# A change to a kernel

A Trainium2 kernel in Tile for eight cores. Each change is traced through the code before it is run; then its result is given, and at the end why.

## The inputs

From the reference program:

~~~python
kernel_name = 'mk_macaron_d1_jaxref_r8_032874'
_drawn_inputs = setup_float32
def setup_float32(seed: int=0):
    np.random.seed(seed)
    _w = jnp.asarray
    def _L0_attn_setup():
        import jax, jax.numpy as jnp
        import numpy as np
        BATCH, SEQ, D_MODEL, N_HEADS, D_HEAD = (2, 256, 256, 16, 128)
        ATTN_SCALE = np.sqrt(D_HEAD).astype(np.float32)
        IGNORE = jnp.float32(-100000.0)
        key = jax.random.key(0)
        ks = jax.random.split(key, 5)
        init = 1.0 / np.sqrt(D_MODEL)
        return {'x': jax.random.normal(ks[0], (BATCH, SEQ, D_MODEL), jnp.float32), 'W_Q': jax.random.normal(ks[1], (N_HEADS, D_MODEL, D_HEAD), jnp.float32) * init, 'W_K': jax.random.normal(ks[2], (N_HEADS, D_MODEL, D_HEAD), jnp.float32) * init, 'W_V': jax.random.normal(ks[3], (N_HEADS, D_MODEL, D_HEAD), jnp.float32) * init, 'W_O': jax.random.normal(ks[4], (N_HEADS, D_HEAD, D_MODEL), jnp.float32) * init, 'b_Q': jnp.zeros((N_HEADS, D_HEAD), jnp.float32), 'b_K': jnp.zeros((N_HEADS, D_HEAD), jnp.float32), 'b_V': jnp.zeros((N_HEADS, D_HEAD), jnp.float32), 'b_O': jnp.zeros((D_MODEL,), jnp.float32)}
    _L0_attn_in = _L0_attn_setup()
    def _L0_ffn_setup():
        import jax, jax.numpy as jnp
        import numpy as np
        H = 256
        E = 8
        TOP_K = 2
        I_MOE = 176
        I_SH = 704
        BS, NT = (2, 64)
        key = jax.random.key(0)
        ks = jax.random.split(key, 7)
        s = lambda d: (1.0 / np.sqrt(d)).astype(np.float32)
        return {'hidden_states': jax.random.normal(ks[0], (BS, NT, H), jnp.float32), 'gate_w': jax.random.normal(ks[1], (E, H), jnp.float32) * s(H), 'w1': jax.random.normal(ks[2], (E, 2 * I_MOE, H), jnp.float32) * s(H), 'w2': jax.random.normal(ks[3], (E, H, I_MOE), jnp.float32) * s(I_MOE), 'shared_gate_up_w': jax.random.normal(ks[4], (2 * I_SH, H), jnp.float32) * s(H), 'shared_down_w': jax.random.normal(ks[5], (H, I_SH), jnp.float32) * s(I_SH), 'shared_gate_w': jax.random.normal(ks[6], (1, H), jnp.float32) * s(H)}
    _L0_ffn_in = _L0_ffn_setup()
    _d = {'L0_attn_x': _L0_attn_in['x'], 'L0_attn_W_Q': _L0_attn_in['W_Q'], 'L0_attn_W_K': _L0_attn_in['W_K'], 'L0_attn_W_V': _L0_attn_in['W_V'], 'L0_attn_W_O': _L0_attn_in['W_O'], 'L0_attn_b_Q': _L0_attn_in['b_Q'], 'L0_attn_b_K': _L0_attn_in['b_K'], 'L0_attn_b_V': _L0_attn_in['b_V'], 'L0_attn_b_O': _L0_attn_in['b_O'], 'L0_ffn_gate_w': _L0_ffn_in['gate_w'], 'L0_ffn_w1': _L0_ffn_in['w1'], 'L0_ffn_w2': _L0_ffn_in['w2'], 'L0_ffn_shared_gate_up_w': _L0_ffn_in['shared_gate_up_w'], 'L0_ffn_shared_down_w': _L0_ffn_in['shared_down_w'], 'L0_ffn_shared_gate_w': _L0_ffn_in['shared_gate_w']}
    _x0 = _d['L0_attn_x']
    _d['L0_attn_x'] = jax.random.normal(jax.random.fold_in(jax.random.key(0), 1), (4, 256, 256), dtype=_x0.dtype)
    del _x0
    return _d
def setup_float32(seed=0):
    import zlib
    import numpy as np
    out = dict(_drawn_inputs(seed))
    spreads = {'L0_attn_b_Q': (0.0, 0.1),
     'L0_attn_b_K': (0.0, 0.1),
     'L0_attn_b_V': (0.0, 0.1),
     'L0_attn_b_O': (0.0, 0.1)}
    factors = {}
    for name, (base, spread) in spreads.items():
        noise = np.random.default_rng([zlib.crc32(name.encode()), seed]).standard_normal(out[name].shape)
        drawn = base * np.exp(spread * noise) if base else spread * noise
        out[name] = jnp.asarray(drawn.astype(out[name].dtype))
    for name, factor in factors.items():
        out[name] = (out[name] * factor).astype(out[name].dtype)
    return out
def setup_inputs():
    return {k: jnp.asarray(v).astype(jnp.bfloat16) for k, v in setup_float32(0).items()}
~~~

## The kernel

This version passes the check below. Lines that stand in the diff are not repeated here, as marked.

~~~python
from concourse import mybir
import concourse.bass as bass
from concourse.libnrt import logical_to_physical_core_id, get_fabric, PhysicalAddress
BF = mybir.dt.bfloat16
F32 = mybir.dt.float32
ALU = mybir.AluOpType
AF = mybir.ActivationFunctionType
AX = mybir.AxisListType
NH = 8
SCALE = 1.0 / (128.0 ** 0.5)
EPS = 1e-5
def input_shard_spec():
    return {
        "L0_attn_x": (("core_a", "core_b"), None, None),
        "L0_attn_W_Q": ("hbm", None, None),
        "L0_attn_W_K": ("hbm", None, None),
        "L0_attn_W_V": ("hbm", None, None),
        "L0_attn_W_O": ("hbm", None, None),
        "L0_attn_b_Q": ("hbm", None),
        "L0_attn_b_K": ("hbm", None),
        "L0_attn_b_V": ("hbm", None),
        "L0_ffn_w1": ("hbm", None, None),
        "L0_ffn_w2": ("hbm", None, None),
        "L0_ffn_shared_down_w": (None, "hbm"),
    }
def phys_of(arm, r):
    return logical_to_physical_core_id(arm.logical - arm.logical % 8 + r) % 8
def mask_between(arm, src, dst):
    a = PhysicalAddress(arm.pa.node_id, arm.pa.rid, src)
    b = PhysicalAddress(arm.pa.node_id, arm.pa.rid, dst)
    return get_fabric().get_dma_mask(arm.pa.rid, int(a.se_id), arm.pa.rid, int(b.se_id))
def kernel(tc, ins, outs):
    nc = tc.nc
    out = outs[0]
    x_in = ins["L0_attn_x"]
    gate_w = ins["L0_ffn_gate_w"]
    gu_w = ins["L0_ffn_shared_gate_up_w"]
    POOL = [mybir.EngineType.Pool]
    with (
        tc.sbuf_pool(name="per", bufs=1) as per,
        tc.sbuf_pool(name="work", bufs=2) as work,
        tc.sbuf_pool(name="small", bufs=4) as small,
        tc.psum_pool(name="ps", bufs=1) as ps,
    ):
        def P(shape, dt, name):
            return per.tile(shape, dt, name=name)
# ... lines 47 to 66 stand in the diff
        sgn = P([88, 4, 256], BF, "sgn")
        sun = P([88, 4, 256], BF, "sun")
        w2n = P([128, 4, 2, 176], BF, "w2n")
        w2c = P([128, 2, 1056], BF, "w2c")
        wq = P([128, NH, 2, 128], BF, "wq")
        wk = P([128, NH, 2, 128], BF, "wk")
        wv = P([128, NH, 2, 128], BF, "wv")
        wo = P([128, NH, 256], BF, "wo")
        bqkv = P([24, 128], BF, "bqkv")
        bo = P([1, 256], BF, "bo")
        nc.sync.dma_start(out=x[:], in_=x_in[0].rearrange("(j p) d -> p j d", p=128))
        w1f = ins["L0_ffn_w1"].rearrange("e i h -> (e i) h").rearrange("(c p) h -> p c h", p=128)
        for g in range(3):
            nc.sync.dma_start(out=w1n[g][:], in_=w1f[:, 4 * g:min(4 * g + 4, 11), :])
        pid = nc.scalar.partition_id()
        par = pid % 2
        nc.scalar.dma_start(out=gwn[8:9, :], in_=ins["L0_ffn_shared_gate_w"][:, :])
        nc.scalar.dma_start(out=gwn[0:4, :], in_=gate_w[bass.ds(par * 4, 4), :])
        nc.scalar.dma_start(out=gwn[4:8, :], in_=gate_w[bass.ds(4 - par * 4, 4), :])
        nc.scalar.dma_start(out=sgn[:], in_=gu_w[bass.ds(par * 352, 352), :].rearrange("(c p) h -> p c h", p=88))
        nc.scalar.dma_start(out=sun[:], in_=gu_w[bass.ds(par * 352 + 704, 352), :].rearrange("(c p) h -> p c h", p=88))
        nc.sync.dma_start(out=w2n[:], in_=ins["L0_ffn_w2"].rearrange("e (p b) i -> p e b i", b=2))
        nc.sync.dma_start(out=w2c[:, :, 704:1056], in_=ins["L0_ffn_shared_down_w"].rearrange("(p b) i -> p b i", b=2))
        nc.sync.dma_start(out=wq[:], in_=ins["L0_attn_W_Q"].rearrange("h (p j) e -> p h j e", j=2))
        nc.sync.dma_start(out=wk[:], in_=ins["L0_attn_W_K"].rearrange("h (p j) e -> p h j e", j=2))
        for i, n in enumerate(("L0_attn_b_Q", "L0_attn_b_K", "L0_attn_b_V")):
            nc.sync.dma_start(out=bqkv[8 * i:8 * i + 8, :], in_=ins[n][:, :])
        nc.sync.dma_start(out=wv[:], in_=ins["L0_attn_W_V"].rearrange("h (p j) e -> p h j e", j=2))
        nc.sync.dma_start(out=wo[:], in_=ins["L0_attn_W_O"].rearrange("h e d -> e h d"))
        nc.sync.dma_start(out=bo[:], in_=ins["L0_attn_b_O"].rearrange("(a d) -> a d", a=1))
        CH = [128] * 8 + [32]
        w1T = P([128, 2, 1408], BF, "w1T")
        sT = P([128, 2, 2, 352], BF, "sT")
        w2T = P([128, 9, 256], BF, "w2T")
# ... lines 101 to 111 stand in the diff
                nc.scalar.copy(out=out_, in_=in_)
# ... lines 113 to 138 stand in the diff
                nc.tensor.transpose(tp[:, j * 16:j * 16 + 9], gwn[:, j::2], ident[0:9, 0:9])
            evac(gwT[:], tp[:, 0:32].rearrange("p (j c) -> p j c", j=2)[:, :, 0:9], "v")
        def prep_w1(g):
            n = 4 if g < 2 else 3
            tp = tp_tile()
            for c in range(n):
                for j in range(2):
                    nc.tensor.transpose(tp[:, j * 512 + c * 128:j * 512 + (c + 1) * 128], w1n[g][:, c, j::2], ident[:])
            for j in range(2):
                evac(w1T[:, j, g * 512:g * 512 + n * 128], tp[:, j * 512:j * 512 + n * 128], "va"[j])
        def prep_s(u):
            src = (sgn, sun)[u]
            tp = tp_tile()
# ... lines 152 to 158 stand in the diff
        def prep_w2(g):
            tp = tp_tile()
            ks = range(4 * g, min(4 * g + 4, 9))
            for n, k in enumerate(ks):
                for b in range(2):
# ... lines 164 to 170 stand in the diff
                nc.tensor.matmul(lg[:, 0:9], lhsT=xT[:, j, t * 128:(t + 1) * 128], rhs=gwT[:, j, :], start=(j == 0), stop=(j == 1))
            l = small.tile([128, 16], F32, name="l", tag="l")
            nc.vector.tensor_copy(out=l[:, 0:9], in_=lg[:, 0:9])
            top = small.tile([128, 8], F32, name="top", tag="top")
            nc.vector.max(out=top[:], in_=l[:, 0:8])
            nh = small.tile([128, 1], F32, name="nh", tag="nh")
            nc.vector.tensor_scalar(out=nh[:], in0=top[:, 0:1], scalar1=top[:, 1:2], scalar2=-0.5, op0=ALU.add, op1=ALU.mult)
            th = small.tile([128, 8], F32, name="th", tag="th")
            nc.scalar.activation(out=th[:, 0:4], in_=l[:, 0:4], func=AF.Tanh, bias=nh[:, 0:1], scale=1.0)
            nc.scalar.activation(out=th[:, 4:5], in_=l[:, 8:9], func=AF.Tanh, scale=0.5)
            mk = small.tile([128, 4], F32, name="mk", tag="mk")
            nc.vector.tensor_scalar(out=mk[:], in0=l[:, 0:4], scalar1=top[:, 1:2], scalar2=None, op0=ALU.is_ge)
            c = small.tile([128, 8], F32, name="c", tag="c")
            nc.vector.scalar_tensor_tensor(out=c[:, 0:4], in0=th[:, 0:4], scalar=1.0, in1=mk[:], op0=ALU.add, op1=ALU.mult)
            nc.vector.tensor_scalar(out=c[:, 4:5], in0=th[:, 4:5], scalar1=1.0, scalar2=None, op0=ALU.add)
            return c
        class FFN:
# ... lines 188 to 225 stand in the diff
                    nc.tensor.matmul(acc[:, 0:256], lhsT=self.hT[0:CH[k], k, :], rhs=w2T[0:CH[k], k, :],
                                     start=(n == 0), stop=(n == 8))
                return acc[:, 0:256].rearrange("t (b p) -> t p b", b=2)
        def nat(ap):
# ... lines 230 to 415 stand in the diff
~~~

## The check

Each version is built for the chip and then run in the instruction-level simulator with its race detector on. The run must end, and the outputs must be finite and agree with the reference within bounds. A version can fail by a data race, a semaphore race, a deadlock, NaN or inf, wrong values, a read of memory that it has not written, or a refusal by the build. The simulator fills memory that was never written with NaN and refuses most reads of bytes that still belong to an earlier tile. Tile gives a tile its slot at its first write; tiles of one tag take their slots in the order in which the code first writes them, while other ready work may be reordered; a deadlock over slots is found when the kernel is built.

## Change 1, to the kernel above

~~~diff
--- before.py
+++ after.py
@@ -47,20 +47,24 @@
         warm = P([128, 2], F32, "warm")
         nc.vector.memset(warm[:], 0.0)
         nc.scalar.activation(out=warm[:, 1:2], in_=warm[:, 0:1], func=AF.Silu)
+        wz = P([128, 512], BF, "wz")
+        nc.vector.memset(wz[:], 0.0)
+        gat = P([128, 8, 2, 256], BF, "gat")
+        nc.vector.memset(gat[:], 0.0)
+        hs_ = [P([128, 1152], BF, f"h{t}") for t in range(2)]
         ident = P([128, 128], BF, "ident")
-        cm = [P([128, 4, 128], BF, "cm0"), P([128, 2, 256], BF, "cm1")]
+        cm = P([128, 4, 128], BF, "cm")
         ones = P([1, 128], BF, "ones")
+        mhalf = P([128, 2], F32, "mhalf")
         nc.gpsimd.memset(ident[:], 0.0)
         nc.gpsimd.affine_select(out=ident[:], in_=ident[:], compare_op=ALU.not_equal, fill=1.0,
                                 base=0, pattern=[[-1, 128]], channel_multiplier=1)
-        for t in range(2):
-            K = 128 * (t + 1)
-            nc.gpsimd.memset(cm[t][:], 0.0)
-            nc.gpsimd.affine_select(out=cm[t][:], in_=cm[t][:], compare_op=ALU.is_ge, fill=-1e30,
-                                    base=K - 128, pattern=[[0, 512 // K], [-1, K]], channel_multiplier=1)
-        nc.gpsimd.memset(ones[:], 0.5)
-        mhalf = P([128, 1], F32, "mhalf")
         nc.gpsimd.memset(mhalf[:], -0.5)
+        def late_consts():
+            nc.gpsimd.memset(cm[:], 0.0)
+            nc.gpsimd.affine_select(out=cm[:], in_=cm[:], compare_op=ALU.is_ge, fill=-1e30,
+                                    base=0, pattern=[[0, 4], [-1, 128]], channel_multiplier=1)
+            nc.gpsimd.memset(ones[:], 0.5)
         x = P([128, 2, 256], BF, "x")
         w1n = [P([128, 4, 256], BF, "w1n0"), P([128, 4, 256], BF, "w1n1"), P([128, 3, 256], BF, "w1n2")]
         gwn = P([9, 256], BF, "gwn")
@@ -101,11 +105,7 @@
         gwT = P([128, 2, 9], BF, "gwT")
         bT = P([128, 24], F32, "bT")
         bqs = P([128, 8], F32, "bqs")
-        cnt = [0]
-        def evac(out_, in_, eng=None):
-            if eng is None:
-                eng = "v" if cnt[0] % 2 == 0 else "a"
-                cnt[0] += 1
+        def evac(out_, in_, eng):
             if eng == "v":
                 nc.vector.tensor_copy(out=out_, in_=in_)
             else:
@@ -113,26 +113,39 @@
         def tp_tile():
             return ps.tile([128, 1024], BF, name="tp", tag="tp", bufs=2)
         def mm_tile():
-            return ps.tile([128, 2, 512], F32, name="mm", tag="mm", bufs=2)
+            return ps.tile([128, 512], F32, name="mm", tag="mm", bufs=4)
         def acc_tile():
             return ps.tile([128, 512], F32, name="acc", tag="acc", bufs=2)
-        def ln(src, dst):
-            st = small.tile([128, 6], F32, name="st", tag="st")
-            mv = small.tile([128, 2], F32, name="mv", tag="mv")
-            rs = small.tile([128, 1], F32, name="rs", tag="rs")
-            nc.vector.bn_stats(out=st[:], in_=src)
-            nc.vector.bn_aggr(out=mv[:], in_=st[:])
-            nc.vector.tensor_scalar(out=mv[:, 1:2], in0=mv[:, 1:2], scalar1=EPS, scalar2=None, op0=ALU.add)
-            nc.gpsimd.tensor_tensor(out=rs[:], in0=mv[:, 1:2], in1=mhalf[:], op=ALU.pow)
-            nc.vector.tensor_scalar(out=dst, in0=src, scalar1=mv[:, 0:1], scalar2=rs[:, 0:1],
-                                    op0=ALU.subtract, op1=ALU.mult)
-        def ln_T(src, xT, t):
-            xn = work.tile([128, 256], BF, name="xn", tag="xn")
-            ln(src, xn[:])
-            tp = tp_tile()
-            for j in range(2):
-                nc.tensor.transpose(tp[:, j * 128:(j + 1) * 128], xn[:, j::2], ident[:])
-            evac(xT[:, :, t * 128:(t + 1) * 128], tp[:, 0:256].rearrange("p (j t) -> p j t", j=2), "v")
+        def warm_pe(n):
+            wt = acc_tile()
+            for _ in range(n):
+                nc.tensor.matmul(wt[:], lhsT=wz[:, 0:128], rhs=wz[:], start=True, stop=True)
+        class LN:
+            def __init__(self, srcs, xT, ts):
+                self.srcs, self.xT, self.ts, n = srcs, xT, ts, len(srcs)
+                self.mv = small.tile([128, n, 2], F32, name="mv", tag="mv")
+                self.rs = small.tile([128, n], F32, name="rs", tag="rs")
+            def stats(self):
+                n, mv = len(self.srcs), self.mv
+                for i, src in enumerate(self.srcs):
+                    st = small.tile([128, 6], F32, name="st", tag="st")
+                    nc.vector.bn_stats(out=st[:], in_=src)
+                    nc.vector.bn_aggr(out=mv[:, i, :], in_=st[:])
+                nc.vector.tensor_scalar(out=mv[:, :, 1], in0=mv[:, :, 1], scalar1=EPS, scalar2=None, op0=ALU.add)
+                nc.gpsimd.tensor_tensor(out=self.rs[:], in0=mv[:, :, 1], in1=mhalf[:, 0:n], op=ALU.pow)
+            def apply(self):
+                self.xn = []
+                for i, src in enumerate(self.srcs):
+                    xn = work.tile([128, 256], BF, name="xn", tag="xn", bufs=3)
+                    nc.vector.tensor_scalar(out=xn[:], in0=src, scalar1=self.mv[:, i, 0:1], scalar2=self.rs[:, i:i + 1],
+                                            op0=ALU.subtract, op1=ALU.mult)
+                    self.xn.append(xn)
+            def transpose(self):
+                for xn, t in zip(self.xn, self.ts):
+                    tp = tp_tile()
+                    for j in range(2):
+                        nc.tensor.transpose(tp[:, j * 128:(j + 1) * 128], xn[:, j::2], ident[:])
+                    evac(self.xT[:, :, t * 128:(t + 1) * 128], tp[:, 0:256].rearrange("p (j t) -> p j t", j=2), "v")
         def prep_gate():
             tp = tp_tile()
             for j in range(2):
@@ -152,7 +165,7 @@
             for c in range(4):
                 for j in range(2):
                     nc.tensor.transpose(tp[:, j * 352 + c * 88:j * 352 + (c + 1) * 88], src[:, c, j::2], ident[0:88, 0:88])
-            evac(sT[:, :, u, :], tp[:, 0:704].rearrange("p (j c) -> p j c", j=2), "va"[u])
+            evac(sT[:, :, u, :], tp[:, 0:704].rearrange("p (j c) -> p j c", j=2), "av"[u])
         def pack_w2():
             for e in range(4):
                 nc.gpsimd.tensor_copy(out=w2c[:, :, e * 176:(e + 1) * 176], in_=w2n[:, e, :, :])
@@ -164,7 +177,7 @@
                     nc.tensor.transpose(tp[0:CH[k], n * 256 + b * 128:n * 256 + (b + 1) * 128],
                                         w2c[:, b, k * 128:k * 128 + CH[k]], ident[:])
             m = len(ks)
-            evac(w2T[0:CH[ks[0]], ks[0]:ks[0] + m, :].rearrange("p c d -> p (c d)"), tp[0:CH[ks[0]], 0:m * 256], "vav"[g])
+            evac(w2T[0:CH[ks[0]], ks[0]:ks[0] + m, :].rearrange("p c d -> p (c d)"), tp[0:CH[ks[0]], 0:m * 256], "vaa"[g])
         def gating(xT, t):
             lg = ps.tile([128, 512], F32, name="lg", tag="acc", bufs=2)
             for j in range(2):
@@ -188,38 +201,41 @@
             def __init__(self, xT, t):
                 self.xT, self.t = xT, t
                 self.xt = [xT[:, j, t * 128:(t + 1) * 128] for j in range(2)]
-                self.h = work.tile([128, 1056], BF, name="h", tag="h")
+                self.h = hs_[t]
                 self.hT = work.tile([128, 9, 128], BF, name="hT", tag="hT")
             def gate(self):
                 self.c = gating(self.xT, self.t)
             def up(self, q):
-                mm = mm_tile()
+                mm = [mm_tile() for _ in range(2)]
                 for b in range(2):
                     for j in range(2):
-                        rhs = w1T[:, j, (2 * q + b) * 352:(2 * q + b + 1) * 352] if q < 2 else sT[:, j, b, :]
-                        nc.tensor.matmul(mm[:, b, 0:352], lhsT=self.xt[j], rhs=rhs, start=(j == 0), stop=(j == 1))
-                sg = work.tile([128, 2, 176], BF, name="sg", tag="sg")
-                h, c = self.h, self.c
+                        if q < 2:
+                            rhs = w1T[:, j, :].rearrange("p (e c) -> p e c", c=352)[:, 2 * q:2 * q + 2, b * 176:(b + 1) * 176]
+                            o = mm[b][:, 0:352].rearrange("p (e c) -> p e c", c=176)
+                        else:
+                            rhs, o = sT[:, j, b, :], mm[b][:, 0:352]
+                        nc.tensor.matmul(o, lhsT=self.xt[j], rhs=rhs, start=(j == 0), stop=(j == 1))
+                sg = work.tile([128, 352], BF, name="sg", tag="sg", bufs=3)
+                nc.scalar.activation(out=sg[:], in_=mm[0][:, 0:352], func=AF.Silu)
+                self.sg, self.u = sg, mm[1]
+            def mul(self, q):
+                h, c, sg, u = self.h, self.c, self.sg, self.u
                 if q < 2:
-                    nc.scalar.activation(out=sg[:], in_=mm[:, :, 0:176], func=AF.Silu)
                     for b in range(2):
                         e = 2 * q + b
-                        nc.vector.scalar_tensor_tensor(out=h[:, e * 176:(e + 1) * 176], in0=sg[:, b, :], scalar=c[:, e:e + 1],
-                                                       in1=mm[:, b, 176:352], op0=ALU.mult, op1=ALU.mult)
+                        nc.vector.scalar_tensor_tensor(out=h[:, e * 176:(e + 1) * 176], in0=sg[:, b * 176:(b + 1) * 176],
+                                                       scalar=c[:, e:e + 1], in1=u[:, b * 176:(b + 1) * 176],
+                                                       op0=ALU.mult, op1=ALU.mult)
                 else:
-                    sgf = sg[:].rearrange("p a b -> p (a b)")
-                    nc.scalar.activation(out=sgf, in_=mm[:, 0, 0:352], func=AF.Silu)
-                    nc.vector.scalar_tensor_tensor(out=h[:, 704:1056], in0=sgf, scalar=c[:, 4:5],
-                                                   in1=mm[:, 1, 0:352], op0=ALU.mult, op1=ALU.mult)
-            def tr(self, q):
+                    nc.vector.scalar_tensor_tensor(out=h[:, 704:1056], in0=sg[:], scalar=c[:, 4:5],
+                                                   in1=u[:, 0:352], op0=ALU.mult, op1=ALU.mult)
+            def tr(self, q, eng):
                 ks = (range(0, 2), range(2, 5), range(5, 9))[q]
                 tp = tp_tile()
                 for n, k in enumerate(ks):
-                    nc.tensor.transpose(tp[0:CH[k], n * 128:(n + 1) * 128], self.h[:, k * 128:k * 128 + CH[k]], ident[:])
-                m = 3 if q == 2 else len(ks)
-                evac(self.hT[:, ks[0]:ks[0] + m, :].rearrange("p c d -> p (c d)"), tp[:, 0:m * 128], "vva"[q])
-                if q == 2:
-                    evac(self.hT[0:32, 8, :], tp[0:32, 384:512], "v")
+                    nc.tensor.transpose(tp[:, n * 128:(n + 1) * 128], self.h[:, k * 128:(k + 1) * 128], ident[:])
+                m = len(ks)
+                evac(self.hT[:, ks[0]:ks[0] + m, :].rearrange("p c d -> p (c d)"), tp[:, 0:m * 128], eng)
             def down(self):
                 acc = acc_tile()
                 for n, k in enumerate(range(9)):
@@ -230,186 +246,267 @@
             return ap.rearrange("t (p b) -> t p b", b=2)
         rcv1 = P([128, 2, 256], BF, "rcv1")
         rcv2 = P([128, 2, 256], BF, "rcv2")
-        gat = P([128, 8, 2, 256], BF, "gat")
-        nc.gpsimd.memset(gat[:], 0.0)
         snd = [P([128, 2, 256], BF, f"snd{i}") for i in range(3)]
-        with tc.collective(replica_groups=[list(range(8))], shared_outs=[rcv1[:], rcv2[:], gat[:]], sems=6) as cc:
-            def pair_send(dst, src, sem):
-                for arm in tc.SwitchCoreId(POOL, n=128):
-                    p = phys_of(arm, (arm.logical % 8) ^ 1)
-                    cc.remote_dma(dst, src, remote_sem=sem, pid=p, routing_id=arm.pa.rid,
-                                  dma_engine_mask=mask_between(arm, arm.pa.pnc, p))
-                cc.wait_inc(sem, 16, acquire=[dst])
-            x1 = P([128, 2, 256], F32, "x1")
-            x2 = P([128, 2, 256], F32, "x2")
-            xT0 = P([128, 2, 256], BF, "xT0")
-            xT1 = P([128, 2, 256], BF, "xT1")
-            xT2 = P([128, 2, 256], BF, "xT2")
-            V = P([128, 2, NH, 128], BF, "V")
-            qT = P([128, 2, NH, 128], BF, "qT")
-            kT = P([128, NH, 256], BF, "kT")
-            zT = P([128, 2, NH, 128], BF, "zT")
-            pn = [P([128, NH, 128], BF, "pn0"), P([128, NH, 256], BF, "pn1")]
-            def finish1(t, f):
-                acc = f.down()
-                nc.scalar.activation(out=nat(snd[0][:, t, :]), in_=acc, func=AF.Copy, scale=0.25)
-                pair_send(rcv1[:, t, :], snd[0][:, t, :], cc.sems[t])
-                nc.vector.scalar_tensor_tensor(out=nat(x1[:, t, :]), in0=acc, scalar=0.25, in1=nat(x[:, t, :]),
-                                               op0=ALU.mult, op1=ALU.add)
-                nc.vector.tensor_add(x1[:, t, :], x1[:, t, :], rcv1[:, t, :])
-                ln_T(x1[:, t, :], xT1, t)
+        def send(dst, src, sem):
+            for arm in tc.SwitchCoreId(POOL, n=128):
+                p = phys_of(arm, (arm.logical % 8) ^ 1)
+                cc.remote_dma(dst, src, remote_sem=sem, pid=p, routing_id=arm.pa.rid,
+                              dma_engine_mask=mask_between(arm, arm.pa.pnc, p))
+        x1 = P([128, 2, 256], F32, "x1")
+        x2 = P([128, 2, 256], F32, "x2")
+        xT0 = P([128, 2, 256], BF, "xT0")
+        xT1 = P([128, 2, 256], BF, "xT1")
+        xT2 = P([128, 2, 256], BF, "xT2")
+        V = P([128, 2, NH, 128], BF, "V")
+        qT = P([128, 2, NH, 128], BF, "qT")
+        kT = P([128, NH, 256], BF, "kT")
+        zT = P([128, 2, NH, 128], BF, "zT")
+        def proj_qk(t, g):
+            ts = slice(t * 128, (t + 1) * 128)
+            mm = [mm_tile() for _ in range(2)]
+            for i, w in enumerate((wq, wk)):
+                for hh in range(4):
+                    for j in range(2):
+                        nc.tensor.matmul(mm[i][:, hh * 128:(hh + 1) * 128], lhsT=w[:, 4 * g + hh, j, :],
+                                         rhs=xT1[:, j, ts], start=(j == 0), stop=(j == 1))
+            nc.vector.scalar_tensor_tensor(
+                out=qT[:, t, 4 * g:4 * g + 4, :], in0=mm[0][:].rearrange("p (h q) -> p h q", h=4), scalar=SCALE,
+                in1=bqs[:, 4 * g:4 * g + 4].unsqueeze(2).to_broadcast([128, 4, 128]), op0=ALU.mult, op1=ALU.add)
+            nc.scalar.copy(out=kT[:, 4 * g:4 * g + 4, ts], in_=mm[1][:].rearrange("p (h k) -> p h k", h=4))
+        def proj_v(t, eng):
+            ts = slice(t * 128, (t + 1) * 128)
+            for hf in range(2):
+                mm = mm_tile()
+                for j in range(2):
+                    nc.tensor.matmul(mm[:].rearrange("p (h e) -> p h e", h=4), lhsT=xT1[:, j, ts],
+                                     rhs=wv[:, hf * 4:(hf + 1) * 4, j, :], start=(j == 0), stop=(j == 1))
+                evac(V[:, t, 4 * hf:4 * hf + 4, :].rearrange("p h e -> p (h e)"), mm[:], eng[hf])
+        class Heads:
+            def __init__(self, t, hs):
+                self.t, self.hs, self.K = t, list(hs), 128 * (t + 1)
+            def scores(self):
+                t, hs, K, n = self.t, self.hs, self.K, len(self.hs)
+                mm = mm_tile()
+                self.s = s = mm[:].rearrange("p (h k) -> p h k", k=K)
+                for i, h in enumerate(hs):
+                    nc.tensor.matmul(s[:, i, :], lhsT=qT[:, t, h, :], rhs=kT[:, h, 0:K], start=True, stop=False)
+                    nc.tensor.matmul(s[:, i, K - 128:K], lhsT=ident[:], rhs=cm[:, 0, :], start=False, stop=True)
+                self.nm = small.tile([128, 4], F32, name="nm", tag="nm")
+                nc.vector.tensor_reduce(out=self.nm[:, 0:n], in_=s, axis=AX.X, op=ALU.max, negate=True)
+            def exps(self):
+                n = len(self.hs)
+                self.sm = small.tile([128, 4], F32, name="sm", tag="sm")
+                self.p = work.tile([128, n, self.K], BF, name="p", tag="p", bufs=4)
+                for i in range(n):
+                    nc.scalar.activation(out=self.p[:, i, :], in_=self.s[:, i, :], func=AF.Exp, bias=self.nm[:, i:i + 1],
+                                         accum_out=self.sm[:, i:i + 1])
+            def norm(self):
+                n = len(self.hs)
+                rc = small.tile([128, 4], F32, name="rc", tag="rc")
+                nc.vector.reciprocal(out=rc[:, 0:n], in_=self.sm[:, 0:n])
+                for i in range(n):
+                    nc.vector.tensor_scalar(out=self.p[:, i, :], in0=self.p[:, i, :], scalar1=rc[:, i:i + 1], scalar2=None,
+                                            op0=ALU.mult)
+            def transpose(self, eng):
+                n, nk = len(self.hs), self.t + 1
+                tp = tp_tile()
+                for i in range(n):
+                    for k in range(nk):
+                        a = (i * nk + k) * 128
+                        nc.tensor.transpose(tp[:, a:a + 128], self.p[:, i, k * 128:(k + 1) * 128], ident[:])
+                self.pT = work.tile([128, n * nk, 128], BF, name="pT", tag="pT", bufs=3)
+                evac(self.pT[:].rearrange("p a q -> p (a q)"), tp[:, 0:n * nk * 128], eng)
+            def av(self, z):
+                nk = self.t + 1
+                for i, h in enumerate(self.hs):
+                    for k in range(nk):
+                        nc.tensor.matmul(z[:, (h % 4) * 128:(h % 4 + 1) * 128], lhsT=V[:, k, h, :], rhs=self.pT[:, i * nk + k, :],
+                                         start=(k == 0), stop=(k == nk - 1))
+        def zevac(t, z, g):
+            nc.vector.tensor_tensor(
+                out=zT[:, t, 4 * g:4 * g + 4, :], in0=z[:].rearrange("p (h q) -> p h q", h=4),
+                in1=bT[:, 16 + 4 * g:20 + 4 * g].unsqueeze(2).to_broadcast([128, 4, 128]), op=ALU.add)
+        def outproj(t):
+            acc = acc_tile()
+            nc.tensor.matmul(acc[:, 0:256], lhsT=ones[:], rhs=bo[:], start=True, stop=False)
+            for h in range(NH):
+                nc.tensor.matmul(acc[:, 0:256], lhsT=zT[:, t, h, :], rhs=wo[:, h, :], start=False, stop=(h == NH - 1))
+            nc.scalar.copy(out=snd[1][:, t, :], in_=acc[:, 0:256])
+            send(rcv2[:, t, :], snd[1][:, t, :], cc.sems[2 + t])
+            nc.vector.tensor_add(x2[:, t, :], acc[:, 0:256], x1[:, t, :])
+        def recv2(t):
+            cc.wait_inc(cc.sems[2 + t], 16, acquire=[rcv2[:, t, :]])
+            nc.vector.tensor_add(x2[:, t, :], x2[:, t, :], rcv2[:, t, :])
+        def finish1(t, f):
+            acc = f.down()
+            nc.scalar.activation(out=nat(snd[0][:, t, :]), in_=acc, func=AF.Copy, scale=0.25)
+            send(rcv1[:, t, :], snd[0][:, t, :], cc.sems[t])
+            nc.vector.scalar_tensor_tensor(out=nat(x1[:, t, :]), in0=acc, scalar=0.25, in1=nat(x[:, t, :]),
+                                           op0=ALU.mult, op1=ALU.add)
+        def recv1(t):
+            cc.wait_inc(cc.sems[t], 16, acquire=[rcv1[:, t, :]])
+            nc.vector.tensor_add(x1[:, t, :], x1[:, t, :], rcv1[:, t, :])
+        def finish3(t, f):
+            acc = f.down()
+            nc.vector.scalar_tensor_tensor(out=nat(snd[2][:, t, :]), in0=acc, scalar=0.25, in1=nat(xh[:, t, :]),
+                                           op0=ALU.mult, op1=ALU.add)
+            for arm in tc.SwitchCoreId(POOL, n=128):
+                me = arm.logical % 8
+                p0 = phys_of(arm, 0)
+                cc.remote_dma(gat[:, me, t, :], snd[2][:, t, :], remote_sem=cc.sems[4 + t], pid=p0, routing_id=arm.pa.rid,
+                              dma_engine_mask=mask_between(arm, arm.pa.pnc, p0))
+        def recv3(t):
+            for arm in tc.SwitchCoreId(POOL, n=128):
+                p0 = phys_of(arm, 0)
+                if arm.logical % 8 == 0:
+                    tot = sum(bin(mask_between(arm, phys_of(arm, r), p0)).count("1") for r in range(8))
+                    cc.wait_inc(cc.sems[4 + t], tot, acquire=[gat[:, :, t, :]])
+            g = gat[:, :, t, :].rearrange("p (b two) d -> p two b d", two=2)
+            nc.vector.tensor_add(res[:, t, :, :], g[:, 0], g[:, 1])
+            nc.sync.dma_start(out=out.rearrange("b (j p) d -> j p b d", p=128)[t], in_=res[:, t, :, :])
+        xh = P([128, 2, 256], F32, "xh")
+        res = P([128, 2, 4, 256], BF, "res")
+        with (
+            tc.manual_schedule(),
+            tc.collective(replica_groups=[list(range(8))], shared_outs=[rcv1[:], rcv2[:], gat[:]], sems=6) as cc,
+        ):
+            warm_pe(7)
             for t in range(2):
-                ln_T(x[:, t, :], xT0, t)
+                nc.vector.memset(hs_[t][:, 1056:1152], 0.0)
+            lx = LN([x[:, 0, :], x[:, 1, :]], xT0, (0, 1))
+            lx.stats()
+            prep_w1(0)
+            lx.apply()
+            lx.transpose()
+            late_consts()
+            pack_w2()
             prep_gate()
             f = [FFN(xT0, t) for t in range(2)]
-            prep_w1(0)
+            prep_w1(1)
             f[0].gate()
             f[1].gate()
-            prep_w1(1)
-            for t in range(2):
-                f[t].up(0)
+            f[0].up(0)
             prep_w1(2)
-            for t in range(2):
-                f[t].tr(0)
-                f[t].up(1)
+            f[0].mul(0)
+            f[0].up(1)
             prep_s(0)
+            f[0].mul(1)
             prep_s(1)
-            f[0].tr(1)
             f[0].up(2)
-            pack_w2()
+            f[0].tr(0, "a")
+            f[0].mul(2)
+            f[0].tr(1, "v")
             for g in range(3):
                 prep_w2(g)
-            f[0].tr(2)
+            f[1].up(0)
+            f[0].tr(2, "v")
+            f[1].mul(0)
             finish1(0, f[0])
-            f[1].tr(1)
+            f[1].up(1)
+            f[1].mul(1)
+            f[1].tr(0, "a")
             f[1].up(2)
-            f[1].tr(2)
+            recv1(0)
+            l0 = LN([x1[:, 0, :]], xT1, (0,))
+            l0.stats()
+            f[1].mul(2)
+            l0.apply()
+            f[1].tr(1, "a")
+            l0.transpose()
+            f[1].tr(2, "a")
+            tpb = tp_tile()
+            nc.tensor.transpose(tpb[:, 0:24], bqkv[:], ident[0:24, 0:24])
+            nc.vector.tensor_copy(out=bT[:], in_=tpb[:, 0:24])
+            nc.vector.tensor_scalar(out=bqs[:], in0=bT[:, 0:8], scalar1=SCALE, scalar2=None, op0=ALU.mult)
             finish1(1, f[1])
-            tp = tp_tile()
-            nc.tensor.transpose(tp[:, 0:24], bqkv[:], ident[0:24, 0:24])
-            nc.vector.tensor_copy(out=bT[:], in_=tp[:, 0:24])
-            nc.vector.tensor_scalar(out=bqs[:], in0=bT[:, 0:8], scalar1=SCALE, scalar2=None, op0=ALU.mult)
-            def qkv(t):
-                ts = slice(t * 128, (t + 1) * 128)
-                for g in range(2):
-                    mm = mm_tile()
-                    for i, w in enumerate((wq, wk)):
-                        for hh in range(4):
-                            for j in range(2):
-                                nc.tensor.matmul(mm[:, i, hh * 128:(hh + 1) * 128], lhsT=w[:, 4 * g + hh, j, :],
-                                                 rhs=xT1[:, j, ts], start=(j == 0), stop=(j == 1))
-                    nc.vector.scalar_tensor_tensor(
-                        out=qT[:, t, 4 * g:4 * g + 4, :], in0=mm[:, 0, :].rearrange("p (h q) -> p h q", h=4), scalar=SCALE,
-                        in1=bqs[:, 4 * g:4 * g + 4].unsqueeze(2).to_broadcast([128, 4, 128]), op0=ALU.mult, op1=ALU.add)
-                    for hh in range(4):
-                        h = 4 * g + hh
-                        nc.scalar.activation(out=kT[:, h, ts], in_=mm[:, 1, hh * 128:(hh + 1) * 128], func=AF.Identity,
-                                             bias=bT[:, 8 + h:9 + h])
-                mm = mm_tile()
-                for hf in range(2):
-                    for j in range(2):
-                        nc.tensor.matmul(mm[:, hf, :].rearrange("p (h e) -> p h e", h=4), lhsT=xT1[:, j, ts],
-                                         rhs=wv[:, hf * 4:(hf + 1) * 4, j, :], start=(j == 0), stop=(j == 1))
-                    evac(V[:, t, 4 * hf:4 * hf + 4, :].rearrange("p h e -> p (h e)"), mm[:, hf, :], "va"[hf])
-            def scores(t, mm, bank, hs):
-                n, K = len(hs), 128 * (t + 1)
-                s = mm[:, bank, :].rearrange("p (h k) -> p h k", k=K)
-                nc.tensor.matmul(s, lhsT=ident[:], rhs=cm[t][:], start=True, stop=False)
-                for i, h in enumerate(hs):
-                    nc.tensor.matmul(s[:, i, :], lhsT=qT[:, t, h, :], rhs=kT[:, h, 0:K], start=False, stop=(i == n - 1))
-                nm = small.tile([128, 4], F32, name="nm", tag="nm")
-                sm = small.tile([128, 4], F32, name="sm", tag="sm")
-                rc = small.tile([128, 4], F32, name="rc", tag="rc")
-                nc.vector.tensor_reduce(out=nm[:, 0:n], in_=s, axis=AX.X, op=ALU.max, negate=True)
-                p = work.tile([128, n, K], BF, name="p", tag=f"p{t}")
-                for i, h in enumerate(hs):
-                    nc.scalar.activation(out=p[:, i, :], in_=s[:, i, :], func=AF.Exp, bias=nm[:, i:i + 1], accum_out=sm[:, i:i + 1])
-                nc.vector.reciprocal(out=rc[:, 0:n], in_=sm[:, 0:n])
-                for i, h in enumerate(hs):
-                    nc.gpsimd.tensor_scalar(out=pn[t][:, h, :], in0=p[:, i, :], scalar1=rc[:, i:i + 1], scalar2=None, op0=ALU.mult)
-            def av(t, z, zi, hs):
-                n, nk = len(hs), t + 1
-                tp = tp_tile()
-                for i, h in enumerate(hs):
-                    for k in range(nk):
-                        nc.tensor.transpose(tp[:, (i * nk + k) * 128:(i * nk + k + 1) * 128], pn[t][:, h, k * 128:(k + 1) * 128], ident[:])
-                pT = work.tile([128, n * nk, 128], BF, name="pT", tag="pT")
-                nc.vector.tensor_copy(out=pT[:].rearrange("p a q -> p (a q)"), in_=tp[:, 0:n * nk * 128])
-                for i, h in enumerate(hs):
-                    for k in range(nk):
-                        nc.tensor.matmul(z[:, (zi + i) * 128:(zi + i + 1) * 128], lhsT=V[:, k, h, :], rhs=pT[:, i * nk + k, :],
-                                         start=(k == 0), stop=(k == nk - 1))
-            def zevac(t, z, g):
-                nc.vector.tensor_tensor(
-                    out=zT[:, t, 4 * g:4 * g + 4, :], in0=z[:].rearrange("p (h q) -> p h q", h=4),
-                    in1=bT[:, 16 + 4 * g:20 + 4 * g].unsqueeze(2).to_broadcast([128, 4, 128]), op=ALU.add)
-            def finish2(t):
-                acc = acc_tile()
-                nc.tensor.matmul(acc[:, 0:256], lhsT=ones[:], rhs=bo[:], start=True, stop=False)
-                for h in range(NH):
-                    nc.tensor.matmul(acc[:, 0:256], lhsT=zT[:, t, h, :], rhs=wo[:, h, :], start=False, stop=(h == NH - 1))
-                nc.scalar.activation(out=snd[1][:, t, :], in_=acc[:, 0:256], func=AF.Copy)
-                pair_send(rcv2[:, t, :], snd[1][:, t, :], cc.sems[2 + t])
-                nc.vector.tensor_add(x2[:, t, :], acc[:, 0:256], x1[:, t, :])
-                nc.vector.tensor_add(x2[:, t, :], x2[:, t, :], rcv2[:, t, :])
-                ln_T(x2[:, t, :], xT2, t)
-            G = [range(4), range(4, 8)]
-            qkv(0)
-            mm = mm_tile()
-            for g in range(2):
-                scores(0, mm, g, G[g])
-            qkv(1)
-            for g in range(2):
-                z = acc_tile()
-                av(0, z, 0, G[g])
-                zevac(0, z, g)
-            mm = mm_tile()
-            scores(1, mm, 0, (0, 1))
-            scores(1, mm, 1, (2, 3))
-            finish2(0)
-            z = acc_tile()
-            av(1, z, 0, (0, 1))
-            mm = mm_tile()
-            scores(1, mm, 0, (4, 5))
-            av(1, z, 2, (2, 3))
-            zevac(1, z, 0)
-            scores(1, mm, 1, (6, 7))
-            z = acc_tile()
-            av(1, z, 0, (4, 5))
+            nc.scalar.activation(out=warm[:, 1:2], in_=warm[:, 0:1], func=AF.Exp)
+            A = [Heads(0, range(4)), Heads(0, range(4, 8))]
+            B = [Heads(1, range(2 * i, 2 * i + 2)) for i in range(4)]
+            proj_qk(0, 0)
+            recv1(1)
+            l1 = LN([x1[:, 1, :]], xT1, (1,))
+            l1.stats()
+            proj_qk(0, 1)
+            l1.apply()
+            A[0].scores()
+            A[0].exps()
+            l1.transpose()
+            A[1].scores()
+            proj_v(0, "aa")
+            A[1].exps()
+            A[0].norm()
+            proj_qk(1, 0)
+            A[0].transpose("v")
+            A[1].norm()
+            proj_qk(1, 1)
+            z0 = acc_tile()
+            A[0].av(z0)
+            A[1].transpose("v")
+            zevac(0, z0, 0)
+            B[0].scores()
+            z1 = acc_tile()
+            A[1].av(z1)
+            B[0].exps()
+            zevac(0, z1, 1)
+            B[1].scores()
+            proj_v(1, "aa")
+            outproj(0)
+            B[1].exps()
+            B[2].scores()
+            B[0].norm()
+            B[0].transpose("v")
+            recv2(0)
+            l0 = LN([x2[:, 0, :]], xT2, (0,))
+            l0.stats()
+            B[1].norm()
+            B[2].exps()
+            z0 = acc_tile()
+            B[0].av(z0)
+            B[3].scores()
+            B[1].transpose("v")
+            B[3].exps()
+            nc.scalar.activation(out=warm[:, 1:2], in_=warm[:, 0:1], func=AF.Silu)
+            B[1].av(z0)
+            l0.apply()
+            zevac(1, z0, 0)
+            B[2].norm()
+            B[2].transpose("a")
+            z1 = acc_tile()
+            B[2].av(z1)
+            l0.transpose()
+            B[3].norm()
+            B[3].transpose("a")
             f = [FFN(xT2, t) for t in range(2)]
             f[0].gate()
+            B[3].av(z1)
+            zevac(1, z1, 1)
+            outproj(1)
             f[0].up(0)
-            av(1, z, 2, (6, 7))
-            zevac(1, z, 1)
+            f[0].mul(0)
             f[0].up(1)
-            finish2(1)
-            f[0].tr(0)
+            f[0].mul(1)
+            f[0].tr(0, "a")
             f[0].up(2)
-            f[0].tr(1)
-            f[0].tr(2)
-            def finish3(t, f):
-                acc = f.down()
-                xh = work.tile([128, 256], F32, name="xh", tag="xh")
-                nc.gpsimd.tensor_scalar(out=xh[:], in0=x2[:, t, :], scalar1=0.5, scalar2=None, op0=ALU.mult)
-                nc.vector.scalar_tensor_tensor(out=nat(snd[2][:, t, :]), in0=acc, scalar=0.25, in1=nat(xh[:]),
-                                               op0=ALU.mult, op1=ALU.add)
-                for arm in tc.SwitchCoreId(POOL, n=128):
-                    me = arm.logical % 8
-                    p0 = phys_of(arm, 0)
-                    cc.remote_dma(gat[:, me, t, :], snd[2][:, t, :], remote_sem=cc.sems[4 + t], pid=p0, routing_id=arm.pa.rid,
-                                  dma_engine_mask=mask_between(arm, arm.pa.pnc, p0))
-                    if me == 0:
-                        tot = sum(bin(mask_between(arm, phys_of(arm, r), p0)).count("1") for r in range(8))
-                        cc.wait_inc(cc.sems[4 + t], tot, acquire=[gat[:, :, t, :]])
+            recv2(1)
+            l1 = LN([x2[:, 1, :]], xT2, (1,))
+            l1.stats()
+            f[0].mul(2)
+            f[0].tr(1, "a")
+            l1.apply()
+            l1.transpose()
+            f[0].tr(2, "a")
+            f[1].gate()
+            f[1].up(0)
+            nc.gpsimd.tensor_scalar(out=xh[:], in0=x2[:], scalar1=0.5, scalar2=None, op0=ALU.mult)
             finish3(0, f[0])
-            f[1].gate()
-            for q in range(3):
-                f[1].up(q)
-            for q in range(3):
-                f[1].tr(q)
+            f[1].mul(0)
+            f[1].up(1)
+            f[1].mul(1)
+            f[1].tr(0, "a")
+            f[1].up(2)
+            f[1].mul(2)
+            f[1].tr(1, "a")
+            f[1].tr(2, "v")
+            recv3(0)
             finish3(1, f[1])
-            res = P([128, 2, 4, 256], BF, "res")
-            for t in range(2):
-                g = gat[:, :, t, :].rearrange("p (b two) d -> p two b d", two=2)
-                nc.vector.tensor_add(res[:, t, :, :], g[:, 0], g[:, 1])
-                nc.sync.dma_start(out=out.rearrange("b (j p) d -> j p b d", p=128)[t], in_=res[:, t, :, :])
+            recv3(1)
~~~

### Trace

1. The hunks in order.
 - Constants: adds `wz`, two persistent `h` buffers of 1152 columns, one `cm` instead of two, and a two-column `mhalf`. The `gat` memset moves to VectorE, and `cm` and `ones` are filled in `late_consts`.
 - Helpers: `evac` must name its engine. `mm` becomes one bank with bufs=4. `warm_pe` is new, and `ln`/`ln_T` become class `LN`.
 - Prep: engine letters change in `prep_s` and `prep_w2`.
 - FFN: `up` puts gates in `mm[0]` and ups in `mm[1]`. `mul` is split off, and `tr` transposes full 128-column chunks.
 - Main body: sends are split from waits, attention becomes `Heads`, the K bias is dropped, and everything runs under `tc.manual_schedule()`.

2. PSUM space. `tp` is 1024 bf16 = 2 KiB, one bank, times 2. `mm` is 512 fp32, one bank, times 4. `acc` (with `lg`) is one bank times 2. That makes 8 banks, exactly the PSUM. Each matmul output stays in one bank: 352 columns in `up`, 512 in `proj_v`.

3. SBUF space. `wz` adds 1 KiB, the `h` buffers 384 bytes, `pT` 1 KiB, `sg` 704 bytes, `xn` 512 bytes. `pn` frees 6 KiB and `cm` 1 KiB; `p` stays at 4 KiB, and `xh` at 2 KiB. The total falls.

4. Can program order deadlock on `mm`? `mm[0]` of an `up` ends at its Silu and `mm[1]` at its `mul`.
 - First FFN: `f[0].up(0)` takes tiles 1 and 2, `mul(0)` ends them, `up(1)` takes 3 and 4, and `mul(1)` precedes `up(2)`. For `f[1]`, `up(2)` stays open across `recv1(0)`, where no other `mm` is requested.
 - Attention: number `B[0].scores()` n and `B[1].scores()` n+1; `proj_v(1)` is n+2 and n+3. `B[2].scores()` needs n back, and `B[0].exps()` is written earlier. `B[3].scores()` needs n+1, ended by `B[1].exps()`.
 - Last: `f[1].up(0)` follows `f[0].mul(2)`.
 No request comes before the last access of the tile four back.

5. The same for `acc`. `warm_pe(7)` takes one, which ends at its seventh matmul. Each `lg` ends at `tensor_copy` into `l`. `z0` is evacuated before `z1` is written for A. Later `z1` is held from `B[2].av(z1)` over `f[0].gate()`, whose `lg` takes the second bank and ends there; then `B[3].av(z1)`, `zevac(1, z1, 1)`, and only afterwards `outproj(1)`. Two banks suffice.

6. SBUF rotation. `p` has 4 slots: `B[2].exps()` takes the fifth tile, after `A[0].transpose("v")`. `pT` has 3: `B[1].transpose` needs A[0]'s back after `A[0].av(z0)`, and `B[3].transpose` needs B[0]'s back after `B[0].av(z0)`. `sm` and `nm` have 4; A[0]'s `sm` is last read in `A[0].norm()`, before `B[2].exps()`. `xn` has 3; the fourth is applied after `lx.transpose()`. Every `tp` is evacuated right after its transposes. All closed.

7. Does `up` pair the right columns? `w1T` has 1408 = 4 × 352 columns. For q=1, b=1 the slice takes experts 2 and 3, columns 176:352 of each, into `o` of shape [128, 2, 176]. `mul` multiplies `sg[:, b*176:...]` with `u` at the same offset, so gate and up match per expert. `up(0)` needs columns 0:704, from `prep_w1(0)` and `(1)`; `up(1)` needs 704:1408, from groups 1 and 2. Both precede. `prep_s(0)` and `(1)` precede `up(2)`.

8. Unwritten bytes in `tr`? The last chunk reads `h[:, 1024:1152]`. `mul(2)` writes up to 1056, and `nc.vector.memset(hs_[t][:, 1056:1152], 0.0)` writes the rest, never overwritten. `tr(0)` reads 0:256 after `mul(0)` (to 352), `tr(1)` reads 256:640 after `mul(1)` (to 704), and `tr(2)` follows `mul(2)`. Each `self.sg, self.u` is consumed before the next `up` on the same object. The second FFN reuses `hs_`, after the first's `tr`.

9. Scores and the written bits. Each head does `start=True` over K columns, then a mask matmul with `start=False` on the last 128. Does the next head's `start=True` spoil the earlier head? The Trainium skill's PSUM page says it clears bits of the bank, not data, and head i is already complete. The mask matmul comes directly after its own head's first matmul, whose bits are set, so it adds. For K=256 no matmul with `stop=True` addresses columns 0:128; the same page says `last_mm` has no observable effect on hardware. `z` groups are likewise opened and finished one at a time.

10. Mask value. `base=0`, pattern `-1` per key: row p keeps keys k ≤ p. For t=1 the last 128 columns are keys 128+k against queries 128+p, the same triangle; the first 128 need no mask.

11. Does dropping the K bias change values? With b_Q still in `qT`, the term q·b_K is one constant per query row and cancels in the softmax. Its magnitude is small with spread 0.1, so `nm` and Exp behave. The V bias stays in `zevac`, and `ones` at 0.5 still halves `bo`.

12. LN operands. `bn_aggr` fills `mv[:, i, :]` before the strided add and the GpSimd `pow` with `mhalf[:, 0:n]`, n at most 2. All are SBUF. `apply` reads `self.rs[:, i:i + 1]` fp32 as a per-partition scalar. Shapes agree, and no GpSimd instruction reads PSUM: `norm` moved to VectorE, and `xh` reads `x2` in SBUF.

13. First reads. `cm` and `ones` are filled in `late_consts()`, before any score or `outproj`. `bT` and `bqs` are made before `proj_qk(0, 0)`. `kT` for t=1 comes from both `proj_qk(1, *)` before `B[0].scores()`; `V` of t=1 from `proj_v(1)` before `B[0].av`. `xh` is computed after `recv2(1)` finishes `x2`, and before `finish3(0)`.

14. Sends and waits. Is there a cycle between cores? Each core does send 0, wait 0, send 1, wait 1 on `cc.sems[0]` and `[1]`, then the same on 2 and 3. Send t never depends on a wait that the peer meets only after needing that send. `finish1(1)` lies after `recv1(0)`, which needs only the peer's send 0. On core 0 `recv3(0)` waits for all first-tile sends, issued by the others before any dependence on core 0's second send. Each semaphore has one wait with the previous target.

15. Remote data. `rcv1`, `rcv2` and `snd` halves are each written once. `gat` is zeroed before the collective opens, as `shared_outs`, and the adds read t=0 while arrivals for t=1 hit other bytes. Core 0's read follows `acquire=[gat[:, :, t, :]]`; other cores read their local zeros. `recv3` leaves most switch arms empty; no printed line forbids that.

16. Weighing. No printed line yields a cycle, an unwritten read or a wrong column. The riskiest new access is the full-chunk read of `h[:, 1024:1152]`, closed by the pad memset; next come the split waits, closed by matching send and receive orders on every core. What remains is builder behaviour around manual order and empty arms. A pass is forecast.

Verdict before the run: it passes the check (chance of passing: 82 in 100).

### Result

The version passed the check.

## Why change 1 passed

A near version failed with a data race:

~~~text
concourse.bass_interp.WorkerRaceCondition: Worker process crashed during simulation: 1 (exit code 1)
Worker 1 raised bass_rust.RaceCondition: Multi-core race on gat_111: prior op issued by core 0, current op issued by core 3 (detected on core 0)
WRITE(gat_111) without proper synchronization with prior op WRITE(gat_111) which is core 0 DVE instruction #5, but this WRITE is only synchronized with core 0 DVE instructions through #0.
Prior Instruction I-196 : DVE Memset wait:S[DMAHOSTGEN0_88]>=16 out=[dt.uint32@gat_111_set:[[2048, 128], [1, 2048]]] mode=Const constant=0  update:S[DVE_88]++1 layer=timed_kernel
[cut]
~~~

From that version to this one:

~~~diff
--- before.py
+++ after.py
@@ -51,4 +51,5 @@
         nc.vector.memset(wz[:], 0.0)
         gat = P([128, 8, 2, 256], BF, "gat")
+        nc.vector.memset(gat[:], 0.0)
         hs_ = [P([128, 1152], BF, f"h{t}") for t in range(2)]
         ident = P([128, 128], BF, "ident")
@@ -373,5 +374,4 @@
             for t in range(2):
                 nc.vector.memset(hs_[t][:, 1056:1152], 0.0)
-            nc.vector.memset(gat[:], 0.0)
             lx = LN([x[:, 0, :], x[:, 1, :]], xT0, (0, 1))
             lx.stats()
~~~

The easiest place to break is `gat`. Seven other cores write into core 0's copy through `cc.remote_dma(gat[:, me, t, :], ...)` in `finish3`, and core 0 first clears the whole buffer. The change moves that clear from GpSimd to VectorE, but keeps `nc.vector.memset(gat[:], 0.0)` beside the allocation, before `tc.collective(...)` opens with `gat[:]` in `shared_outs`.

The near version differs only in placing the same memset inside the block. Its message names core 0's `DVE Memset` I-196, instruction #5, as the prior write, and a write from core 3 synchronized only through core 0's DVE #0. The output pattern, 2048 uint32 per partition, is all 8192 bytes of `gat`. The remote instruction is cut off; it is likely a `finish3` push.

The deciding rule comes from the message and the two placements: a local write to a shared destination must be ordered before a peer's write, and the write placed before the collective opens is. Core 3 exchanges pair data with core 2 only, so no printed pair send carries core 0's later memset to it. `acquire=` orders only core 0's later accesses after the arrivals, so it cannot protect the earlier clear.

A chip run of either version: not run.

The trace in hindsight. The forecast was right. Step 15 decided it with "`gat` is zeroed before the collective opens", though without the ordering rule, and step 16 ranked the `h` padding first instead.

Step 14's "issued by the others before any dependence on core 0's second send" holds for core 0's second `gat` push, in `finish3(1)`, but would be false of its second-tile pair sends. On core 1, `finish3(0)` reads `xh`, computed from all of `x2[:]`, and so needs core 0's second-tile sends into `rcv1` and `rcv2`. There is still no cycle: core 0 issues those before `recv3(0)`. The `cc.wait_inc` itself also holds no engine here; it makes later accesses of the acquired buffer wait.

The pass settles, for the checker, step 16's doubts about manual order and empty arms. Step 15 had said of the latter only that no printed line forbids them.

To carry over. When the initialisation of a buffer that other cores write is moved or given to another engine, check that it still stands before the collective that shares the buffer opens. An `acquire=` on the arrivals does not order an earlier local clear against the remote writes.
